# Attention output transposes moved into the probability-transpose PSUM banks, with the output product, next-step projection, rotation and residual add rescheduled around them

A Trainium2 kernel in raw Bass, reviewed for correctness before it was run.

## The reference

~~~python
import numpy as np
import jax
import jax.numpy as jnp
def _softmax(x, axis=-1):
    return jax.nn.softmax(x, axis=axis)
def _gelu(x):
    return jax.nn.gelu(x, approximate=True)
def _silu(x):
    return jax.nn.silu(x)
def _sigmoid(x):
    return jax.nn.sigmoid(x)
def _layernorm(x, axis=-1, eps=1e-05):
    m = jnp.mean(x, axis=axis, keepdims=True)
    v = jnp.var(x, axis=axis, keepdims=True)
    return (x - m) / jnp.sqrt(v + eps)
def _scatter_add(tgt, idx, src, axis=0):
    return tgt.at[idx].add(src)
def _segment_sum(src, seg, n):
    return jax.ops.segment_sum(src, seg, n)
kernel_name = 'mk_seq_preln_d1_jaxref_r8_9b32d2'
def setup_inputs(seed: int=0):
    np.random.seed(seed)
    _w = jnp.asarray
    def _L0_attn_setup():
        import jax, jax.numpy as jnp
        import numpy as np
        B, S, E = (2, 256, 256)
        H, KVH, D = (32, 8, 64)
        ROPE_THETA = 10000.0
        def apply_rope(t, pos):
            d = t.shape[-1]
            half = d // 2
            inv_freq = 1.0 / ROPE_THETA ** (jnp.arange(half, dtype=jnp.float32) / half)
            ang = pos[:, None].astype(jnp.float32) * inv_freq[None, :]
            cos = jnp.cos(ang)[None, None]
            sin = jnp.sin(ang)[None, None]
            t1, t2 = (t[..., :half], t[..., half:])
            return jnp.concatenate([t1 * cos - t2 * sin, t1 * sin + t2 * cos], axis=-1).astype(t.dtype)
        key = jax.random.key(seed)
        ks = jax.random.split(key, 5)
        sc = 1.0 / np.sqrt(E)
        return {'x': jax.random.normal(ks[0], (B, S, E), jnp.float32), 'Wq': jax.random.normal(ks[1], (E, H * D), jnp.float32) * sc, 'Wk': jax.random.normal(ks[2], (E, KVH * D), jnp.float32) * sc, 'Wv': jax.random.normal(ks[3], (E, KVH * D), jnp.float32) * sc, 'Wo': jax.random.normal(ks[4], (H * D, E), jnp.float32) * sc}
    _L0_attn_in = _L0_attn_setup()
    def _L0_ffn_setup():
        import jax, jax.numpy as jnp
        import numpy as np
        EPS = 1e-07
        def per_token_quant_int8(x, eps=EPS):
            absmax = jnp.max(jnp.abs(x), axis=-1, keepdims=True)
            scale = jnp.maximum(absmax, eps) / 127.0
            q = jnp.clip(jnp.round(x / scale), -128, 127).astype(jnp.int8)
            return (q, scale)
        key = jax.random.key(seed)
        k1, k2, k3, k4 = jax.random.split(key, 4)
        B, S, IN, OUT = (4, 512, 256, 256)
        x = jax.random.normal(k1, (B, S, IN), dtype=jnp.float32)
        weight = jax.random.randint(k2, (OUT, IN), -127, 128, dtype=jnp.int32).astype(jnp.int8)
        w_scale = jax.random.uniform(k3, (OUT, 1), dtype=jnp.float32) * 0.01 + 0.0001
        bias = jax.random.normal(k4, (OUT,), dtype=jnp.float32)
        return {'x': x, 'weight': weight, 'w_scale': w_scale, 'bias': bias}
    _L0_ffn_in = _L0_ffn_setup()
    _d = {'L0_attn_x': _L0_attn_in['x'], 'L0_attn_Wq': _L0_attn_in['Wq'], 'L0_attn_Wk': _L0_attn_in['Wk'], 'L0_attn_Wv': _L0_attn_in['Wv'], 'L0_attn_Wo': _L0_attn_in['Wo'], 'L0_ffn_weight': _L0_ffn_in['weight'], 'L0_ffn_w_scale': _L0_ffn_in['w_scale'], 'L0_ffn_bias': _L0_ffn_in['bias']}
    _x0 = _d['L0_attn_x']
    _d['L0_attn_x'] = jax.random.normal(jax.random.fold_in(jax.random.key(seed), 1), (4, 512, 256), dtype=_x0.dtype)
    del _x0
    return _d
def reference(L0_attn_x, L0_attn_Wq, L0_attn_Wk, L0_attn_Wv, L0_attn_Wo, L0_ffn_weight, L0_ffn_w_scale, L0_ffn_bias):
    def _L0_attn_ref(x, Wq, Wk, Wv, Wo):
        import jax, jax.numpy as jnp
        import numpy as np
        B, S, E = (2, 256, 256)
        H, KVH, D = (32, 8, 64)
        ROPE_THETA = 10000.0
        def apply_rope(t, pos):
            d = t.shape[-1]
            half = d // 2
            inv_freq = 1.0 / ROPE_THETA ** (jnp.arange(half, dtype=jnp.float32) / half)
            ang = pos[:, None].astype(jnp.float32) * inv_freq[None, :]
            cos = jnp.cos(ang)[None, None]
            sin = jnp.sin(ang)[None, None]
            t1, t2 = (t[..., :half], t[..., half:])
            return jnp.concatenate([t1 * cos - t2 * sin, t1 * sin + t2 * cos], axis=-1).astype(t.dtype)
        b, s, _ = x.shape
        g = H // KVH
        q = (x @ Wq).reshape(b, s, H, D).transpose(0, 2, 1, 3)
        k = (x @ Wk).reshape(b, s, KVH, D).transpose(0, 2, 1, 3)
        v = (x @ Wv).reshape(b, s, KVH, D).transpose(0, 2, 1, 3)
        pos = jnp.arange(s)
        q = apply_rope(q, pos)
        k = apply_rope(k, pos)
        k = jnp.repeat(k, g, axis=1)
        v = jnp.repeat(v, g, axis=1)
        scores = jnp.einsum('bhqd,bhkd->bhqk', q, k) / jnp.sqrt(jnp.float32(D))
        causal = jnp.tril(jnp.ones((s, s), dtype=bool))
        scores = jnp.where(causal[None, None], scores, jnp.finfo(x.dtype).min)
        attn = jax.nn.softmax(scores, axis=-1)
        out = jnp.einsum('bhqk,bhkd->bhqd', attn, v)
        out = out.transpose(0, 2, 1, 3).reshape(b, s, H * D)
        return out @ Wo
    def _L0_ffn_ref(x, weight, w_scale, bias):
        import jax, jax.numpy as jnp
        import numpy as np
        EPS = 1e-07
        def per_token_quant_int8(x, eps=EPS):
            absmax = jnp.max(jnp.abs(x), axis=-1, keepdims=True)
            scale = jnp.maximum(absmax, eps) / 127.0
            q = jnp.clip(jnp.round(x / scale), -128, 127).astype(jnp.int8)
            return (q, scale)
        q, in_scale = per_token_quant_int8(x)
        acc = jnp.einsum('bsk,nk->bsn', q, weight, preferred_element_type=jnp.int32)
        out = acc.astype(jnp.float32) * in_scale * w_scale[:, 0] + bias
        return out.astype(jnp.float16)
    x = L0_attn_x
    x = x + _L0_attn_ref(_layernorm(x, axis=-1), L0_attn_Wq, L0_attn_Wk, L0_attn_Wv, L0_attn_Wo)
    x = x + _L0_ffn_ref(_layernorm(x, axis=-1), L0_ffn_weight, L0_ffn_w_scale, L0_ffn_bias)
    return x
_drawn_inputs = setup_inputs
def setup_inputs(seed=0):
    import zlib
    import numpy as np
    out = dict(_drawn_inputs(seed))
    spreads = {}
    factors = {}
    for name, (base, spread) in spreads.items():
        noise = np.random.default_rng([zlib.crc32(name.encode()), seed]).standard_normal(out[name].shape)
        drawn = base * np.exp(spread * noise) if base else spread * noise
        out[name] = jnp.asarray(drawn.astype(out[name].dtype))
    for name, factor in factors.items():
        out[name] = (out[name] * factor).astype(out[name].dtype)
    return out
~~~

## The kernel before

This version passed the check below.

Parts that the change does not touch are left out, as marked.

~~~python
import numpy as np
import concourse.bass as bass
from concourse import mybir
from contextlib import ExitStack
BATCH, SEQ, EMB = 4, 512, 256
HEADS, KV_HEADS, HEAD_DIM = 32, 8, 64
GROUP_HEADS = HEADS // KV_HEADS
LN_EPS, QUANT_EPS, QUANT_MAX = 1e-5, 1e-7, 127.0
P = 128
TOK_TILES = BATCH * SEQ // P
Q_TILES = SEQ // P
K_TILES = EMB // P
STEPS = BATCH * KV_HEADS
UNITS = Q_TILES * GROUP_HEADS
PROJ_TILES = 3
KEYS = 2
GROUP_COLS = (GROUP_HEADS + 2) * HEAD_DIM
LAG = 3
ATTEND_LAG = 2
PROJECT_AT = {0: 0, 1: 1, 4: 2}
ROTATE_AT = {3: 0, 4: 1, 7: 2}
HIGH_AT = {6: 0, 7: 1, 10: 2}
MASKED = -3.0e38
PROB_SCALE = 2.0 ** 14
VALUE_SCALE = 2.0 ** 10
EXPONENT_BITS = 0x7F800000
LEAST_SUM = 1e-30
ROUND_MAGIC = 1.5 * 2.0 ** 23
HI, LO = 0, 1
WO_STAGES = 6
WO_CHUNKS = HEADS * HEAD_DIM // (2 * P)
LN_STEPS = 5
def attention_ffn_kernel(nc: bass.Bass, x: bass.AP, w_group: bass.AP, w_value: bass.AP, w_out: bass.AP,
                         ffn_weight: bass.AP, ffn_scale: bass.AP, ffn_bias: bass.AP,
                         cos_table: bass.AP, sin_table: bass.AP, out: bass.AP):
    f32, f32r, bf16, f16 = mybir.dt.float32, mybir.dt.float32r, mybir.dt.bfloat16, mybir.dt.float16
    ALU, ACT, AX = mybir.AluOpType, mybir.ActivationFunctionType, mybir.AxisListType
# ... lines 38 to 40 left out
    with ctx:
        def sb(name, shape, dt):
            return ctx.enter_context(nc.sbuf_tensor(name, shape, dt))
        def pb(name):
            return ctx.enter_context(nc.psum_tensor(name, [P, 512], f32))
        def sem(name):
            return ctx.enter_context(nc.semaphore(name))
        ident = sb("ident", [P, P], f32)
        ident_b = sb("ident_b", [P, P], bf16)
        mask = sb("mask", [P, P], bf16)
# ... lines 51 to 54 left out
        sin = sb("sin", [P, SEQ], f32)
        resid = sb("resid", [P, TOK_TILES, EMB], f32)
        xT = sb("xT", [P, 2, K_TILES, TOK_TILES * P], f32r)
        value = sb("value", [P, 2, TOK_TILES, KV_HEADS * HEAD_DIM], f16)
        wo = sb("wo", [P, 2, HEADS * HEAD_DIM // P, EMB], f32r)
        wv = sb("wv", [P, 2, K_TILES, KV_HEADS * HEAD_DIM], f32r)
        wg_raw = [sb(f"wg_raw{n}", [P, K_TILES, GROUP_COLS], f32) for n in range(2)]
        wg = [sb(f"wg{n}", [P, 2, K_TILES, GROUP_COLS], f32r) for n in range(2)]
        vg = [sb(f"vg{n}", [P, 2, Q_TILES, HEAD_DIM], f16) for n in range(2)]
        qT = [sb(f"qT{n}", [P, GROUP_HEADS, SEQ], f32r) for n in range(2)]
        kT = [sb(f"kT{n}", [P, 2, SEQ], f32r) for n in range(2)]
# ... lines 66 to 106 left out
        vg_loaded = [sem(f"vg_loaded{n}") for n in range(2)]
        wv_hi, wv_lo, wo_hi, wo_lo = sem("wv_hi"), sem("wv_lo"), sem("wo_hi"), sem("wo_lo")
        wg_hi, wg_lo = sem("wg_hi"), sem("wg_lo")
        stats_done, aggr_done, ln_step, root_done = sem("stats_done"), sem("aggr_done"), sem("ln_step"), sem("root_done")
        xn_ready, xn_turned, xT_hi, xT_lo = sem("xn_ready"), sem("xn_turned"), sem("xT_hi"), sem("xT_lo")
        v_done, v_hi, v_lo = sem("v_done"), sem("v_hi"), sem("v_lo")
        wv_step, wv_summed, pow_spread, pow_kept = sem("wv_step"), sem("wv_summed"), sem("pow_spread"), sem("pow_kept")
        proj_done, raw_kept = sem("proj_done"), sem("raw_kept")
        swapped = [sem(f"swapped{n}") for n in range(PROJ_TILES)]
        rope_first, rope_second, rope_done, hi_kept, lo_kept = sem("rope_first"), sem("rope_second"), sem("rope_done"), sem("hi_kept"), sem("lo_kept")
        q_placed = [sem(f"q_placed{n}") for n in range(2)]
        scores_done, max_done, exp_done = sem("scores_done"), sem("max_done"), sem("exp_done")
        turned, probT_hi, probT_lo, pv_done = sem("turned"), sem("probT_hi"), sem("probT_lo"), sem("pv_done")
        inv_done, o_normed, o_turned = sem("inv_done"), sem("o_normed"), sem("o_turned")
        oT_hi, oT_lo, wo_done, resid_added = sem("oT_hi"), sem("oT_lo"), sem("wo_done"), sem("resid_added")
        fw_cast, fw_turned, fwT_kept = sem("fw_cast"), sem("fw_turned"), sem("fwT_kept")
        amax_done, quant_step, q_ready, q_turned = sem("amax_done"), sem("quant_step"), sem("q_ready"), sem("q_turned")
        qT_kept, ffn_done, ffn_step, out_ready, stored = sem("qT_kept"), sem("ffn_done"), sem("ffn_step"), sem("out_ready"), sem("stored")
        block = ctx.enter_context(nc.Block())
        LAST = STEPS // 2 - 1
        def all_steps(eng, body):
            body(0, 0, True, False)
            body(0, 1, False, False)
            with eng.Fori(1, LAST) as it:
                body(it, 0, False, False)
                body(it, 1, False, False)
            body(LAST, 0, False, False)
            body(LAST, 1, False, True)
        def following(it, par):
            return (it, 1) if par == 0 else (it + 1, 0)
        def tile_no(it, par, j):
            return it * (2 * PROJ_TILES) + (PROJ_TILES * par + j), j, it * 2 + par
        def unit_no(it, par, u):
            return it * (2 * UNITS) + (par * UNITS + u)
        def part_no(it, par, v):
            return it * (2 * Q_TILES) + (par * Q_TILES + v)
        def query_part(it, par, v):
            if v >= 0:
                return it, par, v
            return (it - 1, 1, v + Q_TILES) if par == 0 else (it, 0, v + Q_TILES)
        def query_tile(v):
            return Q_TILES - 1 - v
        @block.sync
        def _(sp):
            for k in range(K_TILES):
                sp.dma_start(raw[k][:, :], w_value[k * P:(k + 1) * P, :]).then_inc(wv_loaded, 16)
            for b in range(BATCH):
                sp.dma_start(resid[:, b * Q_TILES:(b + 1) * Q_TILES, :],
                             x_tiles[:, b * Q_TILES:(b + 1) * Q_TILES, :]).then_inc(x_loaded, 16)
            sp.dma_start(cos[:, :], cos_table).then_inc(tables_loaded, 16)
            sp.dma_start(sin[:, :], sin_table).then_inc(tables_loaded, 16)
            sp.dma_start(fw_raw[:, :, :], ffn_weight.rearrange("(t p) k -> p t k", p=P)).then_inc(ffn_loaded, 16)
            sp.dma_start(fscale[:, :], ffn_scale.rearrange("n o -> o n").partition_broadcast(P)).then_inc(ffn_loaded, 16)
            sp.dma_start(fbias[:, :], ffn_bias.rearrange("(o n) -> o n", o=1).partition_broadcast(P)).then_inc(ffn_loaded, 16)
            for c in range(WO_CHUNKS):
                if c >= WO_STAGES:
                    sp.wait_ge(wo_lo, c - WO_STAGES + 1)
                sp.dma_start(wo_stage[c % WO_STAGES].rearrange("p (t n) -> p t n", n=EMB),
                             w_out[c * 2 * P:(c + 1) * 2 * P, :].rearrange("(t p) n -> p t n", p=P))\
                    .then_inc(wo_loaded[c % WO_STAGES], 16)
            def swap_halves(it, par, j):
                T, ring, _ = tile_no(it, par, j)
                sp.wait_ge(raw_kept, T + 1)
                for q in range(4):
                    o = q ^ 1
                    sp.dma_start(swp[ring][32 * q:32 * q + 32, :], raw[ring][32 * o:32 * o + 32, :])\
                        .then_inc(swapped[ring], 16)
            def place_queries(it, par, j):
                T, _, _ = tile_no(it, par, j)
# ... lines 176 to 186 left out
            projected(0, 0)
            def step(it, par, first, last):
                if not last:
                    projected(*following(it, par))
# ... lines 191 to 196 left out
        def _(pool):
# ... lines 198 to 204 left out
            def load_values(it, par):
# ... lines 206 to 209 left out
                if not (isinstance(it, int) and it == 0):
                    pool.wait_ge(pv_done, unit_no(it, par, -UNITS))
                for a in (HI, LO):
                    nc.gpsimd.dma_start(vg[par][:, a, :, :], value[:, a, bass.ds(b * Q_TILES, Q_TILES),
# ... lines 214 to 217 left out
            nc.gpsimd.memset(ones[:, :], 1.0).then_inc(const_ready, 1)
            nc.gpsimd.memset(ident[:, :], 0.0).then_inc(const_zeroed, 1)
            nc.gpsimd.memset(ident_b[:, :], 0.0).then_inc(const_zeroed, 1)
            nc.gpsimd.memset(mask[:, :], 0.0).then_inc(const_zeroed, 1)
# ... lines 222 to 228 left out
            def split_group_weights(it, par):
# ... lines 230 to 233 left out
                nc.gpsimd.tensor_tensor(wg[par][:, HI, :, :], wg_raw[par][:, :, :],
                                        zero[:, :].unsqueeze(2).broadcast_to([P, K_TILES, GROUP_COLS]),
                                        ALU.add).then_inc(wg_hi, 1)
                pool.wait_ge(wg_hi, t + 1)
                nc.gpsimd.tensor_tensor(wg[par][:, LO, :, :], wg_raw[par][:, :, :],
                                        wg[par][:, HI, :, :].bitcast(f32), ALU.subtract).then_inc(wg_lo, 1)
            for par in range(2):
                split_group_weights(0, par)
            def rotate_second(it, par, j):
                T, ring, use = tile_no(it, par, j)
                pool.wait_ge(swapped[ring], use * 64 + 64)
                nc.gpsimd.tensor_tensor(swp[ring][:, :], swp[ring][:, :], sin[:, :], ALU.mult).then_inc(rope_second, 1)
                pool.wait_ge(rope_second, T + 1)
                pool.wait_ge(rope_first, T + 1)
                nc.gpsimd.tensor_tensor(raw[ring][:, :], raw[ring][:, :], swp[ring][:, :], ALU.add).then_inc(rope_done, 1)
            def keep_low(it, par, j):
                T, ring, _ = tile_no(it, par, j)
                pool.wait_ge(hi_kept, T + 1)
                high, low = (kT[par][:, HI, :], kT[par][:, LO, :]) if j == KEYS else (q_hi[j], q_lo[j])
                nc.gpsimd.tensor_tensor(low, raw[ring][:, :], high.bitcast(f32), ALU.subtract).then_inc(lo_kept, 1)
            def rotate_and_split(it, par):
                rotate_second(it, par, 0)
# ... lines 256 to 262 left out
            load_values(0, 0)
            def step(it, par, first, last):
                more = not (isinstance(it, int) and it == LAST)
                if more:
# ... lines 267 to 274 left out
        def _(pe):
            def turn_xn(t):
# ... lines 277 to 282 left out
                last.then_inc(xn_turned, 1)
            def split_product(out_ap, left, right, n):
                for k in range(n):
                    for a, b in ((HI, HI), (HI, LO), (LO, HI)):
# ... lines 287 to 305 left out
            for g in range(KV_HEADS):
                for a in range(2):
                    last = nc.tensor.matmul(x_bank[HEAD_DIM * a:HEAD_DIM * (a + 1), g:g + 1],
                                            wv_pow[:, g * HEAD_DIM:(g + 1) * HEAD_DIM], ident[:, 0:1],
                                            start=True, stop=True)
            last.then_inc(pow_spread, 1)
# ... lines 312 to 317 left out
            for n in range(K_TILES):
                for k in range(K_TILES):
                    last = nc.tensor.transpose(o_bank[:, :].bitcast(bf16)[:, k * EMB + n * P:k * EMB + (n + 1) * P],
                                               fw_b[:, n, k * P:(k + 1) * P], ident_b[:, :])
            last.then_inc(fw_turned, 1)
            def project(it, par, j):
                b = (it * 2 + par) // KV_HEADS
                cols = slice(j * P, (j + 1) * P)
                if j == 0:
                    pe.wait_ge(wg_lo, it * 2 + (par + 1))
                split_product(x_bank[:, :],
                              lambda a, k: wg[par][:, a, k, cols],
                              lambda c, k: xT[:, c, k, bass.ds(b * SEQ, SEQ)], K_TILES).then_inc(proj_done, 1)
            def scores(it, par, u):
                i, h = query_tile(u // GROUP_HEADS), u % GROUP_HEADS
                U, n = unit_no(it, par, u), (i + 1) * P
                if not (isinstance(U, int) and U < 4):
                    pe.wait_ge(exp_done, U - 3)
                if u == 0:
                    pe.wait_ge(lo_kept, tile_no(it, par, KEYS)[0] + 1)
                if u in (0, 2):
                    pe.wait_ge(q_placed[h // 2], it * 128 + (64 * par + 64))
                bank, q = s_bank[(par * UNITS + u) % 4], qT[par][:, h, i * P:(i + 1) * P]
                nc.tensor.matmul(bank[:, 0:n], q, kT[par][:, HI, 0:n], start=True, stop=False)
                nc.tensor.matmul(bank[:, 0:n], q, kT[par][:, LO, 0:n], start=False, stop=False)
                nc.tensor.matmul(bank[:, i * P:n], ident_b[:, :], mask[:, :], start=False, stop=True)\
                    .then_inc(scores_done, 1)
            def turn(it, par, u):
                i, U, ring = query_tile(u // GROUP_HEADS), unit_no(it, par, u), u % 2
                pe.wait_ge(exp_done, U + 1)
                if not (isinstance(U, int) and U < 2):
                    pe.wait_ge(probT_lo, U - 1)
                for k in range(i + 1):
                    last = nc.tensor.transpose(t_bank[ring][:, k * P:(k + 1) * P],
                                               prob[ring][:, k * P:(k + 1) * P], ident[:, :])
                last.then_inc(turned, 1)
            def attend(it, par, u):
                h, U, ring, i = u % GROUP_HEADS, unit_no(it, par, u), u % 4, query_tile(u // GROUP_HEADS)
                pe.wait_ge(probT_lo, U + 1)
                if u == 0:
                    pe.wait_ge(vg_loaded[par], it * 32 + 32)
                if h == 0 and not (isinstance(U, int) and U == 0):
                    pe.wait_ge(o_normed, part_no(it, par, u // GROUP_HEADS))
                for k in range(i + 1):
                    for a, b in ((HI, HI), (HI, LO), (LO, HI)):
                        last = nc.tensor.matmul(o_bank[:, h * HEAD_DIM:(h + 1) * HEAD_DIM],
                                                probT[ring][:, a, k * P:(k + 1) * P], vg[par][:, b, k, :],
                                                start=(k == 0 and (a, b) == (HI, HI)),
                                                stop=(k == i and (a, b) == (LO, HI)))
                last.then_inc(pv_done, 1)
            def turn_output(it, par, v):
                J = part_no(it, par, v)
                pe.wait_ge(o_normed, J + 1)
                if not (isinstance(J, int) and J == 0):
                    pe.wait_ge(resid_added, J)
                for a in range(2):
                    last = nc.tensor.transpose(x_bank[:, a * P:(a + 1) * P], o_norm[:, a * P:(a + 1) * P], ident[:, :])
                last.then_inc(o_turned, 1)
            def out_product(it, par, v):
                g, J = (it * 2 + par) % KV_HEADS, part_no(it, par, v)
                pe.wait_ge(oT_lo, J + 1)
                split_product(x_bank[:, EMB:2 * EMB],
                              lambda a, k: oT[:, a, k * P:(k + 1) * P],
                              lambda c, k: wo[:, c, g * 2 + k, :], 2).then_inc(wo_done, 1)
            for j in range(PROJ_TILES):
                if j >= 1:
                    pe.wait_ge(raw_kept, j)
                project(0, 0, j)
            pe.wait_ge(xT_lo, TOK_TILES)
            for u in range(LAG):
                scores(0, 0, u)
            def step(it, par, first, last):
                nit, npar = following(it, par)
                T = it * 6 + (3 * par + 3)
                J = part_no(it, par, 0)
                for u in range(UNITS):
                    if u + LAG < UNITS:
                        scores(it, par, u + LAG)
                    elif not last:
                        scores(nit, npar, u + LAG - UNITS)
                    turn(it, par, u)
                    if u >= ATTEND_LAG:
                        attend(it, par, u - ATTEND_LAG)
                    elif not first:
                        attend(it - 1 if par == 0 else it, 1 - par, UNITS + u - ATTEND_LAG)
                    if u in PROJECT_AT and not last:
                        j = PROJECT_AT[u]
                        if j == 1 or first:
                            pe.wait_ge(raw_kept, T + j)
                        else:
                            pe.wait_ge(resid_added, J - 1 if j == 0 else J)
                        project(nit, npar, j)
                    if u % 4 == 2 and not (first and u == 2):
                        if u == 2 and not last:
                            pe.wait_ge(raw_kept, T + 2)
                        if u == 6 and not last:
                            pe.wait_ge(raw_kept, T + 3)
                        turn_output(*query_part(it, par, u // 4 - 1))
                    if u % 4 == 3 and not (first and u == 3):
                        if first and u == 7:
                            pe.wait_ge(wo_lo, WO_CHUNKS)
                        out_product(*query_part(it, par, u // 4 - 1))
            all_steps(pe, step)
            for u in range(UNITS - ATTEND_LAG, UNITS):
                attend(LAST, 1, u)
            turn_output(LAST, 1, Q_TILES - 1)
            out_product(LAST, 1, Q_TILES - 1)
            def turn_quant(t):
                pe.wait_ge(q_ready, t + 1)
                if t >= 2:
                    pe.wait_ge(qT_kept, t - 1)
                for k in range(K_TILES):
                    last = nc.tensor.transpose(t_bank[t % 2][:, :].bitcast(bf16)[:, k * P:(k + 1) * P],
                                               qi[t % 2][:, k * P:(k + 1) * P], ident_b[:, :])
                last.then_inc(q_turned, 1)
            def ffn_product(t):
                pe.wait_ge(qT_kept, t + 1)
                if t >= 4:
                    pe.wait_ge(ffn_step, 3 * (t - 4) + 1)
                for k in range(K_TILES):
                    last = nc.tensor.matmul(s_bank[t % 4][:, 0:EMB], qiT[t % 2][:, k, :], fwT[:, k, :],
                                            start=(k == 0), stop=(k == K_TILES - 1))
                last.then_inc(ffn_done, 1)
# ... lines 441 to 447 left out
        def _(act):
            for k in range(K_TILES):
                act.wait_ge(wv_step, K_TILES + 4 + k)
                nc.scalar.activation(wv[:, HI, k, :], raw[k][:, :], ACT.Copy).then_inc(wv_hi, 1)
            def keep_value(t):
                act.wait_ge(v_done, t + 1)
                nc.scalar.activation(value[:, HI, t, :], t_bank[t % 2][:, :], ACT.Copy).then_inc(v_hi, 1)
            def scale_wo(c):
                if c == 0:
                    act.wait_ge(pow_kept, 1)
                act.wait_ge(wo_loaded[c % WO_STAGES], 16 * (c // WO_STAGES) + 16)
                nc.scalar.activation(wo[:, HI, 2 * c:2 * c + 2, :].rearrange("p t n -> p (t n)"), wo_stage[c % WO_STAGES],
                                     ACT.Copy, scale=pow_rows[:, c:c + 1]).then_inc(wo_hi, 1)
            def root(n):
                act.wait_ge(ln_step, n)
                nc.scalar.activation(root_t[:, :], ve[:, :], ACT.Sqrt).then_inc(root_done, 1)
            root(1)
            for t in range(TOK_TILES):
                act.wait_ge(xn_turned, t + 1)
                nc.scalar.activation(xT[:, HI, :, t * P:(t + 1) * P],
                                     s_bank[t % 4][:, 0:EMB].rearrange("p (k n) -> p k n", k=K_TILES),
                                     ACT.Copy).then_inc(xT_hi, 1)
                if t >= 1:
                    keep_value(t - 1)
# ... lines 472 to 474 left out
            act.wait_ge(fw_turned, 1)
            nc.scalar.activation(fwT[:, :, :].rearrange("p k n -> p (k n)"), o_bank[:, :].bitcast(bf16)[:, 0:2 * EMB],
                                 ACT.Copy).then_inc(fwT_kept, 1)
            def keep_raw(it, par, j):
                T, ring, _ = tile_no(it, par, j)
                act.wait_ge(proj_done, T + 1)
                if not (isinstance(T, int) and T < PROJ_TILES):
                    act.wait_ge(lo_kept, T - 2)
                nc.scalar.activation(raw[ring][:, :], x_bank[:, :], ACT.Copy,
                                     scale=(1.0 if j == KEYS else HEAD_DIM ** -0.5)).then_inc(raw_kept, 1)
            def keep_high(it, par, j):
                T, ring, _ = tile_no(it, par, j)
                act.wait_ge(rope_done, T + 1)
                if not (isinstance(it, int) and it == 0):
                    act.wait_ge(scores_done, unit_no(it, par, -UNITS))
                if j < KEYS and not (isinstance(T, int) and T < PROJ_TILES):
                    act.wait_ge(q_placed[j], it * 128 + 64 * par)
                dst = kT[par][:, HI, :] if j == KEYS else q_hi[j]
                nc.scalar.activation(dst, raw[ring][:, :], ACT.Copy).then_inc(hi_kept, 1)
            def exponentials(it, par, u):
                U, n = unit_no(it, par, u), (query_tile(u // GROUP_HEADS) + 1) * P
                slot = par * UNITS + u
                act.wait_ge(max_done, U + 1)
                if not (isinstance(U, int) and U < 2):
                    act.wait_ge(turned, U - 1)
                nc.scalar.activation(prob[u % 2][:, 0:n], s_bank[slot % 4][:, 0:n], ACT.Exp,
                                     bias=neg_max[:, slot % 4:slot % 4 + 1],
                                     accum_out=row_sum[:, slot:slot + 1]).then_inc(exp_done, 1)
            def keep_probT(it, par, u):
                U, n = unit_no(it, par, u), (query_tile(u // GROUP_HEADS) + 1) * P
                act.wait_ge(turned, U + 1)
                if not (isinstance(U, int) and U < 4):
                    act.wait_ge(pv_done, U - 3)
                nc.scalar.activation(probT[u % 4][:, HI, 0:n], t_bank[u % 2][:, 0:n], ACT.Copy,
                                     scale=PROB_SCALE).then_inc(probT_hi, 1)
            def keep_oT(it, par, v):
                J = part_no(it, par, v)
                act.wait_ge(o_turned, J + 1)
                if not (isinstance(J, int) and J == 0):
                    act.wait_ge(wo_done, J)
                nc.scalar.activation(oT[:, HI, :], x_bank[:, 0:EMB], ACT.Copy).then_inc(oT_hi, 1)
            for j in range(PROJ_TILES):
                keep_raw(0, 0, j)
                if j >= 1:
                    keep_high(0, 0, j - 1)
            keep_high(0, 0, 2)
            act.wait_ge(wo_lo, WO_CHUNKS)
            for u in range(LAG - 1):
                exponentials(0, 0, u)
            def step(it, par, first, last):
                nit, npar = following(it, par)
                for u in range(UNITS):
                    keep_probT(it, par, u)
                    if u + LAG - 1 < UNITS:
                        exponentials(it, par, u + LAG - 1)
                    elif not last:
                        exponentials(nit, npar, u + LAG - 1 - UNITS)
                    if u in PROJECT_AT and not last:
                        keep_raw(nit, npar, PROJECT_AT[u])
                    if u in HIGH_AT and not last:
                        keep_high(nit, npar, HIGH_AT[u])
                    if u % 4 == 2 and not (first and u == 2):
                        keep_oT(*query_part(it, par, u // 4 - 1))
            all_steps(act, step)
            keep_oT(LAST, 1, Q_TILES - 1)
            root(2 + LN_STEPS)
            for t in range(TOK_TILES):
# ... lines 542 to 544 left out
                nc.scalar.activation(qiT[t % 2][:, :, :].rearrange("p k n -> p (k n)"),
                                     t_bank[t % 2][:, :].bitcast(bf16)[:, 0:EMB], ACT.Copy).then_inc(qT_kept, 1)
        @block.vector
        def _(dve):
            def normaliser(n):
                nc.vector.tensor_scalar(ve[:, :], mean_var[:, :, 1], LN_EPS, None, ALU.add).then_inc(ln_step, 1)
                dve.wait_ge(root_done, n + 1)
                at = n * (LN_STEPS + 1) + 1
                for out_ap, fn in (
                    (tmp, lambda o: nc.vector.reciprocal(o, root_t[:, :])),
                    (tmp, lambda o: nc.vector.tensor_tensor(o, tmp[:, :], ve[:, :], ALU.mult)),
                    (tmp, lambda o: nc.vector.tensor_tensor(o, tmp[:, :], root_t[:, :], ALU.add)),
                    (tmp, lambda o: nc.vector.tensor_scalar(o, tmp[:, :], 0.5, None, ALU.mult)),
                    (rstd, lambda o: nc.vector.reciprocal(o, tmp[:, :])),
# ... lines 559 to 587 left out
            dve.wait_ge(pow_spread, 1)
            nc.vector.tensor_copy(pow_rows[:, :], x_bank[:, 0:KV_HEADS]).then_inc(pow_kept, 1)
            statistics(0)
            def value_low(t):
# ... lines 592 to 594 left out
            def wo_low(c):
                dve.wait_ge(wo_hi, c + 1)
                nc.vector.scalar_tensor_tensor(out=wo[:, LO, 2 * c:2 * c + 2, :].rearrange("p t n -> p (t n)"),
                                               in0=wo_stage[c % WO_STAGES], scalar=pow_rows[:, c:c + 1],
                                               in1=wo[:, HI, 2 * c:2 * c + 2, :].rearrange("p t n -> p (t n)").bitcast(f32),
                                               op0=ALU.mult, op1=ALU.subtract).then_inc(wo_lo, 1)
            def normalise(t):
                if t >= 2:
# ... lines 603 to 607 left out
            for k in range(K_TILES):
                dve.wait_ge(wv_hi, k + 1)
                nc.vector.tensor_tensor(wv[:, LO, k, :], raw[k][:, :], wv[:, HI, k, :].bitcast(f32),
                                        ALU.subtract).then_inc(wv_lo, 1)
            for t in range(TOK_TILES):
                dve.wait_ge(xT_hi, t + 1)
                cols = slice(t * P, (t + 1) * P)
                nc.vector.tensor_tensor(xT[:, LO, :, cols],
                                        s_bank[t % 4][:, 0:EMB].rearrange("p (k n) -> p k n", k=K_TILES),
                                        xT[:, HI, :, cols].bitcast(f32), ALU.subtract).then_inc(xT_lo, 1)
                if t + 2 < TOK_TILES:
                    normalise(t + 2)
                if t >= 1:
                    value_low(t - 1)
                if t % 2 == 1:
                    wo_low(t // 2)
            value_low(TOK_TILES - 1)
            dve.wait_ge(ffn_loaded, 48)
            nc.vector.tensor_copy(fw_b[:, :, :], fw_raw[:, :, :].bitcast(mybir.dt.int8)).then_inc(fw_cast, 1)
            dve.wait_ge(tables_loaded, 32)
            def rotate_first(it, par, j):
                T, ring, use = tile_no(it, par, j)
                dve.wait_ge(swapped[ring], use * 64 + 64)
                nc.vector.tensor_tensor(raw[ring][:, :], raw[ring][:, :], cos[:, :], ALU.mult).then_inc(rope_first, 1)
            def keep_probT_low(it, par, u):
                U, n = unit_no(it, par, u), (query_tile(u // GROUP_HEADS) + 1) * P
                dve.wait_ge(probT_hi, U + 1)
                nc.vector.scalar_tensor_tensor(out=probT[u % 4][:, LO, 0:n], in0=t_bank[u % 2][:, 0:n], scalar=PROB_SCALE,
                                               in1=probT[u % 4][:, HI, 0:n], op0=ALU.mult, op1=ALU.subtract)\
                    .then_inc(probT_lo, 1)
            def maxima(it, par, u):
                U, slot, n = unit_no(it, par, u), (par * UNITS + u) % 4, (query_tile(u // GROUP_HEADS) + 1) * P
                dve.wait_ge(scores_done, U + 1)
                nc.vector.tensor_reduce(neg_max[:, slot:slot + 1], s_bank[slot][:, 0:n], AX.X, ALU.max,
                                        negate=True).then_inc(max_done, 1)
            def normalise_output(it, par, v):
                J = part_no(it, par, v)
                at = par * UNITS + v * GROUP_HEADS
                dve.wait_ge(pv_done, J * GROUP_HEADS + GROUP_HEADS)
                if not (isinstance(J, int) and J == 0):
                    dve.wait_ge(o_normed, J)
                nc.vector.reciprocal(row_inv[:, :], row_sum[:, at:at + GROUP_HEADS]).then_inc(inv_done, 1)
                dve.wait_ge(inv_done, J + 1)
                if not (isinstance(J, int) and J == 0):
                    dve.wait_ge(o_turned, J)
                heads = lambda ap: ap.rearrange("p (h d) -> p h d", d=HEAD_DIM)
                nc.vector.scalar_tensor_tensor(out=heads(o_norm[:, :]), in0=heads(o_bank[:, 0:GROUP_HEADS * HEAD_DIM]),
                                               scalar=1.0 / (PROB_SCALE * VALUE_SCALE),
                                               in1=row_inv[:, :].unsqueeze(2).broadcast_to([P, GROUP_HEADS, HEAD_DIM]),
                                               op0=ALU.mult, op1=ALU.mult).then_inc(o_normed, 1)
            def keep_oT_low(it, par, v):
                J = part_no(it, par, v)
                dve.wait_ge(oT_hi, J + 1)
                nc.vector.tensor_tensor(oT[:, LO, :], x_bank[:, 0:EMB], oT[:, HI, :].bitcast(f32),
                                        ALU.subtract).then_inc(oT_lo, 1)
            def add_product(it, par, v):
                J = part_no(it, par, v)
                b = (it * 2 + par) // KV_HEADS
                dve.wait_ge(wo_done, J + 1)
                if not (isinstance(J, int) and J == 0):
                    dve.wait_ge(resid_added, J)
                tile = resid[:, bass.ds(b * Q_TILES + query_tile(v), 1), :].rearrange("p o n -> p (o n)")
                nc.vector.tensor_tensor(tile, x_bank[:, EMB:2 * EMB], tile, ALU.add).then_inc(resid_added, 1)
            for j in range(PROJ_TILES):
                rotate_first(0, 0, j)
            for u in range(LAG):
                maxima(0, 0, u)
            def step(it, par, first, last):
                nit, npar = following(it, par)
                for u in range(UNITS):
                    if u % 4 == 0 and not (first and u < 8):
                        add_product(*query_part(it, par, u // 4 - 2))
                    if u + LAG < UNITS:
                        maxima(it, par, u + LAG)
                    elif not last:
                        maxima(nit, npar, u + LAG - UNITS)
                    if u % 4 == 3 and not (first and u == 3):
                        keep_oT_low(*query_part(it, par, u // 4 - 1))
                    if u % 4 == 1 and not (first and u == 1):
                        normalise_output(*query_part(it, par, u // 4 - 1))
                    keep_probT_low(it, par, u)
                    if u in ROTATE_AT and not last:
                        rotate_first(nit, npar, ROTATE_AT[u])
            all_steps(dve, step)
            add_product(LAST, 1, Q_TILES - 2)
            normalise_output(LAST, 1, Q_TILES - 1)
            keep_oT_low(LAST, 1, Q_TILES - 1)
            add_product(LAST, 1, Q_TILES - 1)
            dve.wait_ge(resid_added, STEPS * Q_TILES)
            statistics(1)
            for t in range(TOK_TILES):
# ... lines 699 to 710 left out
            def quantise(t):
# ... lines 712 to 717 left out
                nc.vector.tensor_scalar(qb, qa, -QUANT_MAX - 1.0, ROUND_MAGIC,
                                        ALU.max, ALU.add).then_inc(quant_step, 1)
                dve.wait_ge(quant_step, at + 2)
                if t >= 2:
# ... lines 722 to 724 left out
            def finish(t):
# ... lines 726 to 732 left out
                if t >= 1:
                    dve.wait_ge(out_ready, t)
                nc.vector.tensor_tensor(ffn16[:, :], scaled, fbias[:, :], ALU.add).then_inc(ffn_step, 2)
                dve.wait_ge(ffn_step, 3 * t + 3)
                nc.vector.tensor_tensor(resid[:, t, :], resid[:, t, :], ffn16[:, :], ALU.add).then_inc(out_ready, 1)
            quantise(0)
            quantise(1)
# ... lines 740 to 743 left out
_OUTS = [((BATCH, SEQ, EMB), "float32")]
# ... lines 745 to 751 left out
def kernel(**inputs):
# ... lines 753 to 764 left out
    for name, v in ins:
        arrays[f"in_{name}"] = v
        args.append(nc.dram_tensor(f"in_{name}", v.shape, mybir.dt.from_np(v.dtype), kind="ExternalInput").ap())
    for i, (shape, dtype) in enumerate(_OUTS):
        args.append(nc.dram_tensor(f"out_{i}", shape, mybir.dt.from_np(np.dtype(dtype)), kind="ExternalOutput").ap())
# ... lines 770 to 773 left out
~~~

## The change

The change takes the transposes of the normalised attention output out of `x_bank` and threads them through the two `t_bank` banks used for the probability transposes. `x_bank` is then shared only by the next step's projection and the output product. `unit_bank` and `output_bank` keep the two banks strictly alternating, with one output transpose slotted in after every third unit of a group of four. The output product moves one unit later, and the projection, rotation and high-part copies move two units later, so that the tensor engine waits less on the other engines.

~~~diff
--- before.py
+++ after.py
@@ -16,11 +16,11 @@
 KEYS = 2
 GROUP_COLS = (GROUP_HEADS + 2) * HEAD_DIM
 LAG = 3
 ATTEND_LAG = 2
-PROJECT_AT = {0: 0, 1: 1, 4: 2}
-ROTATE_AT = {3: 0, 4: 1, 7: 2}
-HIGH_AT = {6: 0, 7: 1, 10: 2}
+PROJECT_AT = {2: 0, 3: 1, 6: 2}
+ROTATE_AT = {5: 0, 6: 1, 9: 2}
+HIGH_AT = {8: 0, 9: 1, 12: 2}
 MASKED = -3.0e38
 PROB_SCALE = 2.0 ** 14
 VALUE_SCALE = 2.0 ** 10
 EXPONENT_BITS = 0x7F800000
@@ -145,8 +145,12 @@
                 return it, par, v
             return (it - 1, 1, v + Q_TILES) if par == 0 else (it, 0, v + Q_TILES)
         def query_tile(v):
             return Q_TILES - 1 - v
+        def unit_bank(u):
+            return t_bank[(u + (u + 1) // 4) % 2]
+        def output_bank(v):
+            return t_bank[v % 2]
         @block.sync
         def _(sp):
             for k in range(K_TILES):
                 sp.dma_start(raw[k][:, :], w_value[k * P:(k + 1) * P, :]).then_inc(wv_loaded, 16)
@@ -345,11 +349,14 @@
             def turn(it, par, u):
                 i, U, ring = query_tile(u // GROUP_HEADS), unit_no(it, par, u), u % 2
                 pe.wait_ge(exp_done, U + 1)
                 if not (isinstance(U, int) and U < 2):
-                    pe.wait_ge(probT_lo, U - 1)
+                    if u % 4:
+                        pe.wait_ge(probT_lo, U if u % 4 == 3 else U - 1)
+                    elif not (isinstance(U, int) and U == 4):
+                        pe.wait_ge(oT_lo, part_no(it, par, u // 4) - 1)
                 for k in range(i + 1):
-                    last = nc.tensor.transpose(t_bank[ring][:, k * P:(k + 1) * P],
+                    last = nc.tensor.transpose(unit_bank(u)[:, k * P:(k + 1) * P],
                                                prob[ring][:, k * P:(k + 1) * P], ident[:, :])
                 last.then_inc(turned, 1)
             def attend(it, par, u):
                 h, U, ring, i = u % GROUP_HEADS, unit_no(it, par, u), u % 4, query_tile(u // GROUP_HEADS)
@@ -365,19 +372,17 @@
                                                 start=(k == 0 and (a, b) == (HI, HI)),
                                                 stop=(k == i and (a, b) == (LO, HI)))
                 last.then_inc(pv_done, 1)
             def turn_output(it, par, v):
-                J = part_no(it, par, v)
-                pe.wait_ge(o_normed, J + 1)
-                if not (isinstance(J, int) and J == 0):
-                    pe.wait_ge(resid_added, J)
+                pe.wait_ge(probT_lo, unit_no(it, par, 4 * v + 6))
+                pe.wait_ge(o_normed, part_no(it, par, v) + 1)
                 for a in range(2):
-                    last = nc.tensor.transpose(x_bank[:, a * P:(a + 1) * P], o_norm[:, a * P:(a + 1) * P], ident[:, :])
+                    last = nc.tensor.transpose(output_bank(v)[:, a * P:(a + 1) * P], o_norm[:, a * P:(a + 1) * P], ident[:, :])
                 last.then_inc(o_turned, 1)
             def out_product(it, par, v):
                 g, J = (it * 2 + par) % KV_HEADS, part_no(it, par, v)
                 pe.wait_ge(oT_lo, J + 1)
-                split_product(x_bank[:, EMB:2 * EMB],
+                split_product(x_bank[:, 0:EMB],
                               lambda a, k: oT[:, a, k * P:(k + 1) * P],
                               lambda c, k: wo[:, c, g * 2 + k, :], 2).then_inc(wo_done, 1)
             for j in range(PROJ_TILES):
                 if j >= 1:
@@ -395,33 +400,37 @@
                         scores(it, par, u + LAG)
                     elif not last:
                         scores(nit, npar, u + LAG - UNITS)
                     turn(it, par, u)
-                    if u >= ATTEND_LAG:
-                        attend(it, par, u - ATTEND_LAG)
-                    elif not first:
-                        attend(it - 1 if par == 0 else it, 1 - par, UNITS + u - ATTEND_LAG)
                     if u in PROJECT_AT and not last:
                         j = PROJECT_AT[u]
                         if j == 1 or first:
                             pe.wait_ge(raw_kept, T + j)
                         else:
                             pe.wait_ge(resid_added, J - 1 if j == 0 else J)
                         project(nit, npar, j)
+                    if u % 4 == 0 and not (first and u < 8):
+                        if u in (4, 8) and not last:
+                            pe.wait_ge(raw_kept, T + (2 if u == 4 else 3))
+                        else:
+                            pe.wait_ge(resid_added, J + (u // 4 - 2))
+                        if first and u == 8:
+                            pe.wait_ge(wo_lo, WO_CHUNKS)
+                        out_product(*query_part(it, par, u // 4 - 2))
+                    attended = u - ATTEND_LAG
+                    if attended >= 0:
+                        attend(it, par, attended)
+                    elif not first:
+                        attend(it - 1 if par == 0 else it, 1 - par, attended + UNITS)
                     if u % 4 == 2 and not (first and u == 2):
-                        if u == 2 and not last:
-                            pe.wait_ge(raw_kept, T + 2)
-                        if u == 6 and not last:
-                            pe.wait_ge(raw_kept, T + 3)
                         turn_output(*query_part(it, par, u // 4 - 1))
-                    if u % 4 == 3 and not (first and u == 3):
-                        if first and u == 7:
-                            pe.wait_ge(wo_lo, WO_CHUNKS)
-                        out_product(*query_part(it, par, u // 4 - 1))
             all_steps(pe, step)
             for u in range(UNITS - ATTEND_LAG, UNITS):
                 attend(LAST, 1, u)
+            pe.wait_ge(resid_added, STEPS * Q_TILES - 2)
+            out_product(LAST, 1, Q_TILES - 2)
             turn_output(LAST, 1, Q_TILES - 1)
+            pe.wait_ge(resid_added, STEPS * Q_TILES - 1)
             out_product(LAST, 1, Q_TILES - 1)
             def turn_quant(t):
                 pe.wait_ge(q_ready, t + 1)
                 if t >= 2:
@@ -504,16 +513,16 @@
                 U, n = unit_no(it, par, u), (query_tile(u // GROUP_HEADS) + 1) * P
                 act.wait_ge(turned, U + 1)
                 if not (isinstance(U, int) and U < 4):
                     act.wait_ge(pv_done, U - 3)
-                nc.scalar.activation(probT[u % 4][:, HI, 0:n], t_bank[u % 2][:, 0:n], ACT.Copy,
+                nc.scalar.activation(probT[u % 4][:, HI, 0:n], unit_bank(u)[:, 0:n], ACT.Copy,
                                      scale=PROB_SCALE).then_inc(probT_hi, 1)
             def keep_oT(it, par, v):
                 J = part_no(it, par, v)
                 act.wait_ge(o_turned, J + 1)
                 if not (isinstance(J, int) and J == 0):
                     act.wait_ge(wo_done, J)
-                nc.scalar.activation(oT[:, HI, :], x_bank[:, 0:EMB], ACT.Copy).then_inc(oT_hi, 1)
+                nc.scalar.activation(oT[:, HI, :], output_bank(v)[:, 0:EMB], ACT.Copy).then_inc(oT_hi, 1)
             for j in range(PROJ_TILES):
                 keep_raw(0, 0, j)
                 if j >= 1:
                     keep_high(0, 0, j - 1)
@@ -631,9 +640,9 @@
                 nc.vector.tensor_tensor(raw[ring][:, :], raw[ring][:, :], cos[:, :], ALU.mult).then_inc(rope_first, 1)
             def keep_probT_low(it, par, u):
                 U, n = unit_no(it, par, u), (query_tile(u // GROUP_HEADS) + 1) * P
                 dve.wait_ge(probT_hi, U + 1)
-                nc.vector.scalar_tensor_tensor(out=probT[u % 4][:, LO, 0:n], in0=t_bank[u % 2][:, 0:n], scalar=PROB_SCALE,
+                nc.vector.scalar_tensor_tensor(out=probT[u % 4][:, LO, 0:n], in0=unit_bank(u)[:, 0:n], scalar=PROB_SCALE,
                                                in1=probT[u % 4][:, HI, 0:n], op0=ALU.mult, op1=ALU.subtract)\
                     .then_inc(probT_lo, 1)
             def maxima(it, par, u):
                 U, slot, n = unit_no(it, par, u), (par * UNITS + u) % 4, (query_tile(u // GROUP_HEADS) + 1) * P
@@ -657,26 +666,26 @@
                                                op0=ALU.mult, op1=ALU.mult).then_inc(o_normed, 1)
             def keep_oT_low(it, par, v):
                 J = part_no(it, par, v)
                 dve.wait_ge(oT_hi, J + 1)
-                nc.vector.tensor_tensor(oT[:, LO, :], x_bank[:, 0:EMB], oT[:, HI, :].bitcast(f32),
+                nc.vector.tensor_tensor(oT[:, LO, :], output_bank(v)[:, 0:EMB], oT[:, HI, :].bitcast(f32),
                                         ALU.subtract).then_inc(oT_lo, 1)
             def add_product(it, par, v):
                 J = part_no(it, par, v)
                 b = (it * 2 + par) // KV_HEADS
                 dve.wait_ge(wo_done, J + 1)
                 if not (isinstance(J, int) and J == 0):
                     dve.wait_ge(resid_added, J)
                 tile = resid[:, bass.ds(b * Q_TILES + query_tile(v), 1), :].rearrange("p o n -> p (o n)")
-                nc.vector.tensor_tensor(tile, x_bank[:, EMB:2 * EMB], tile, ALU.add).then_inc(resid_added, 1)
+                nc.vector.tensor_tensor(tile, x_bank[:, 0:EMB], tile, ALU.add).then_inc(resid_added, 1)
             for j in range(PROJ_TILES):
                 rotate_first(0, 0, j)
             for u in range(LAG):
                 maxima(0, 0, u)
             def step(it, par, first, last):
                 nit, npar = following(it, par)
                 for u in range(UNITS):
-                    if u % 4 == 0 and not (first and u < 8):
+                    if u % 4 == 1 and not (first and u < 8):
                         add_product(*query_part(it, par, u // 4 - 2))
                     if u + LAG < UNITS:
                         maxima(it, par, u + LAG)
                     elif not last:
~~~

## The check

The check is the build for the chip, then a run in the instruction-level simulator with its race detector on. The run must end, and the outputs must be finite and agree with the reference within bounds. The ways it can end:

A. it passes
B. a data race: two accesses to the same memory (SBUF, PSUM or DRAM) that nothing orders, a PSUM bank conflict among them
C. a semaphore race: a wait that different increments can meet, or an increment or clear that is not ordered with a wait and can change what the wait sees
D. deadlock or hang: instructions wait on each other for ever, whether the build finds the cycle, the simulator stops, or the run times out
E. NaN or inf turns up in an output or on the way
F. wrong values: finite, but they differ from the reference by more than the check allows
G. a read of memory that was never written or still holds another tile's data, or an access out of bounds
H. the build refuses the kernel: no space, an operand or instruction that the hardware rules do not allow, or a check of the builder such as low-precision accumulation
I. the chip stops the program with an error

## The review, before the run

**`t_bank` alternation.** `unit_bank` gives 0,1,0,0,1,0,1,1,0,1,0,0,1,0,1,1 for u = 0..15. Output transposes land after u = 2, 6, 10, 14 in banks 1, 0, 1, 0. The merged order is 0,1,0,(1),0,1,0,1,(0),1,0,1,0,(1),0,1,0,1,(0),1, which alternates and returns to 0 at the next step. Each write must therefore wait for the use two places earlier.
- u%4 of 1 or 2: the earlier use is unit U-2, so `probT_lo >= U-1`. Correct.
- u%4 of 3: the earlier use is U-1, so `probT_lo >= U`. Correct.
- u%4 of 0: the earlier use is an output transpose, so `oT_lo >= part_no(u//4) - 1`. Correct. U == 4 has no such transpose and is covered by the wait at U == 3.
- Output transpose: the earlier use is the unit at u = 4v+5, so `probT_lo >= unit_no(4v+6)`. Correct inside the loop. For v = 3 called from the next step, it equals that step's U at u = 2.

ACT reads before DVE on each bank through `probT_hi` and `oT_hi`, so the two never read one bank together.

**`x_bank`.**
- Output products at u = 4 and 8 wait `raw_kept` T+2 and T+3, which cover projections 1 and 2.
- Those at u = 0 and 12 wait `resid_added` J-2 and J+1, the preceding adds.
- Projection 0 at u = 2 waits J-1, which DVE reaches at u = 1.
- Projection 2 at u = 6 waits J, reached at u = 5.
- The `last` branch gives J-2, J-1, J, J+1. All are right, and all are reachable.

**`oT`.** `keep_oT` waits `wo_done >= J`. The product it needs is issued two units earlier on PE, so there is no cycle.

**First step.** Projections wait `raw_kept` 3, 4, 5. The product at u = 8 waits `raw_kept` 6 and `wo_lo` 8. `add_product` starts at u = 9. No blocked order was found.

**Rotation and split.** The keys' high copy moves to ACT u = 12 and next-step scores start at PE u = 13, guarded by `lo_kept` and `q_placed`. This is tight but ordered.

**Numerics and shapes.** Operands keep their shapes and dtypes. The output product is now alone in columns 0:256 of its bank when it starts.

**The tail (least trusted).** After `all_steps`, PE calls `turn_output(LAST, 1, Q_TILES - 1)`. That function now begins with `pe.wait_ge(probT_lo, unit_no(it, par, 4 * v + 6))`.
- STEPS = 32, so LAST = 15. UNITS = 16 and v = 3.
- The target is 15*32 + 16 + 18 = 514.
- In the code shown, `probT_lo` is incremented only by `keep_probT_low`, once per unit. That is 32*16 = 512 increments over the whole run.

Inside the loop, part 3 is always turned from u = 2 of the following step, so two further units exist and the formula holds. After the last step no such units exist, and the function has no guard for that call. PE would wait for 514 with the semaphore stopped at 512.

The rest follows from that:
- `o_turned` stays at 127, so ACT's `keep_oT(LAST, 1, 3)` waits for 128.
- DVE finishes `add_product(LAST, 1, 2)` and `normalise_output`, then `keep_oT_low` waits for `oT_hi` 128.
- The FFN phase is never reached.

The preceding tail calls do complete: `resid_added` reaches 126, and `out_product(LAST, 1, 2)` finds `oT_lo` at 127.

No unordered access was found on the way to that point, so nothing should be reported before the hang.

Chances: A 2%, B 3%, C 1%, D 91%, E 0.5%, F 1%, G 0.5%, H 0.5%, I 0.5%.
Forecast: D

## The result

The version deadlocked.

~~~text
DeadlockException: Deadlock detected!
simulate(): machine quiescent with 6 timeline(s) still parked — deadlock:
  core 0 I-249: parked on SemWait { wait: SyncWait { sync_type: semaphore, id: 173, ant_name: Some("out_ready"), wait_mode: sem_ge_imm, wait_value: Some(1), wait_reg: None }, receive_overhead_ns: 0 }
  core 0 I-3189: parked on SemWait { wait: SyncWait { sync_type: semaphore, id: 154, ant_name: Some("probT_lo"), wait_mode: sem_ge_imm, wait_value: Some(514), wait_reg: None }, receive_overhead_ns: 12 }
  core 0 I-4310: parked on SemWait { wait: SyncWait { sync_type: semaphore, id: 158, ant_name: Some("o_turned"), wait_mode: sem_ge_imm, wait_value: Some(128), wait_reg: None }, receive_overhead_ns: 4 }
  core 0 I-5466: parked on SemWait { wait: SyncWait { sync_type: semaphore, id: 159, ant_name: Some("oT_hi"), wait_mode: sem_ge_imm, wait_value: Some(128), wait_reg: None }, receive_overhead_ns: 7 }
  core 0 I-5468: parked on DeviceAcquire { device: Engine { engine: DVE, component: WAIT_STAGE }, role: OTHER, parts: DeviceParts { mask: 65535, mode: 0 } }
  core 0 I-5834: parked on SemWait { wait: SyncWait { sync_type: semaphore, id: 96, ant_name: Some("barrier_Pool_Activation_PE_DVE_SP_gather"), wait_mode: sem_ge_imm, wait_value: Some(4), wait_reg: None }, receive_overhead_ns: 8 }
  The program has branches, so an instruction said to be still to come may never run.
  Core 0: PE is stuck at I-3189 (EventSemaphore, just before kernel.py:379): probT_lo (Sem154) is 512 and must be >= 514. Everything found on this core that adds to it has run; DVE I-5455 (TensorScalarPtr, kernel.py:644) is the last in program order.
  Core 0: SP is stuck at I-249 (DMACopy, kernel.py:198): out_ready (Sem173) is 0 and must be >= 1. DVE I-5608 (TensorTensor, kernel.py:746) would add 1, but comes 88 instructions after I-5466, where DVE is stuck; 15 more instructions would add to it.
  Core 0: PL is stuck at I-5834 (EventSemaphore, just after kernel.py:257): barrier_Pool_Activation_PE_DVE_SP_gather (Sem96) is 0 and must be >= 4. ACT I-5825 (Drain, just after kernel.py:554) would add 1, but comes 35 instructions after I-4310, where ACT is stuck; 3 more instructions would add to it.
  Core 0: DVE is stuck at I-5466 (TensorTensor, kernel.py:670): oT_hi (Sem159) is 127 and must be >= 128. ACT I-4311 (Activation, kernel.py:524) would add 1, but comes 1 instruction after I-4310, where ACT is stuck.
[cut]
~~~

## The repair

A later version passed the same check. Against the failing version:

~~~diff
--- before.py
+++ after.py
@@ -367,19 +367,20 @@
                     pe.wait_ge(o_normed, part_no(it, par, u // GROUP_HEADS))
                 for k in range(i + 1):
                     for a, b in ((HI, HI), (HI, LO), (LO, HI)):
                         last = nc.tensor.matmul(o_bank[:, h * HEAD_DIM:(h + 1) * HEAD_DIM],
                                                 probT[ring][:, a, k * P:(k + 1) * P], vg[par][:, b, k, :],
                                                 start=(k == 0 and (a, b) == (HI, HI)),
                                                 stop=(k == i and (a, b) == (LO, HI)))
                 last.then_inc(pv_done, 1)
             def turn_output(it, par, v):
-                pe.wait_ge(probT_lo, unit_no(it, par, 4 * v + 6))
+                at_end = isinstance(it, int) and (it, par, v) == (LAST, 1, Q_TILES - 1)
+                pe.wait_ge(probT_lo, unit_no(it, par, UNITS if at_end else 4 * v + 6))
                 pe.wait_ge(o_normed, part_no(it, par, v) + 1)
                 for a in range(2):
                     last = nc.tensor.transpose(output_bank(v)[:, a * P:(a + 1) * P], o_norm[:, a * P:(a + 1) * P], ident[:, :])
                 last.then_inc(o_turned, 1)
             def out_product(it, par, v):
                 g, J = (it * 2 + par) % KV_HEADS, part_no(it, par, v)
                 pe.wait_ge(oT_lo, J + 1)
                 split_product(x_bank[:, 0:EMB],
                               lambda a, k: oT[:, a, k * P:(k + 1) * P],
~~~

## Why

**The fault.** `turn_output` gained `pe.wait_ge(probT_lo, unit_no(it, par, 4 * v + 6))`. The target counts the units up to and including the last one that uses the same `t_bank` bank before the output transpose. The transpose of part v is issued after the probability transpose at u = 4v + 6, and the previous user of its bank is the unit at u = 4v + 5. So `probT_lo >= unit_no(4v + 6)` is the right count wherever two more units follow the part.

For v = 3 the target is `unit_no(it, par, 18)`, two past the step's 16 units. Inside the loop this call is made at u = 2 of the following step, so those two units exist.

After `all_steps(pe, step)` the same function is called once more, as `turn_output(LAST, 1, Q_TILES - 1)`. There is no following step:
- STEPS is 32, so LAST is 15.
- The target is 15 * 32 + 16 + 18 = 514.
- `keep_probT_low` adds one to `probT_lo` per unit, 32 * 16 = 512 in all.

**How the message comes about.**
1. On PE the tail runs in order: the last attends, `out_product(LAST, 1, Q_TILES - 2)`, then this wait. PE parks with "probT_lo (Sem154) is 512 and must be >= 514". The tool adds "Everything found on this core that adds to it has run".
2. On ACT, `keep_oT(LAST, 1, Q_TILES - 1)` follows the loop and waits for `o_turned` 128. The transpose that would add it comes after PE's parked wait.
3. On DVE, `keep_oT_low(LAST, 1, Q_TILES - 1)` waits for `oT_hi` 128, which is at 127. The copy that adds it is the instruction after ACT's parked wait.
4. SP waits for `out_ready`, whose increments come later on DVE. Pool waits at the closing barrier.

This is not a cycle of engines. PE waits for increments that no instruction makes, and the others queue behind it.

**The repair.** Both changed lines do the work. `at_end` picks out exactly the tail call. Inside the Fori `it` is not an integer, and in the unrolled last step the calls reach only part 3 of the previous step and parts 0 to 2 of the last. For that one call the target becomes `unit_no(LAST, 1, UNITS)` = 480 + 32 = 512, and every other call keeps its formula.

**Cure or silence.** It is a cure. Without the two extra units, the last user of bank 1 before this transpose is the unit at u = 15, since `unit_bank(15)` and `output_bank(3)` are both `t_bank[1]`. A count of 512 says that DVE has finished reading that unit, so the bank is free. The lower target matches the real order at the end. The version with this change passed the same check, so nothing else in the change had to be altered for it.

**Not settled.** The 512 wait may be redundant. `attend(LAST, 1, 15)` has already waited for `probT_lo` 512 earlier on PE. Dropping the wait for the tail call would then be an equal repair, but that is not run. What the repair does for speed is not shown either.

## On a chip

It would hang on a chip too: by the code, no instruction ever raises `probT_lo` past 512, so PE's wait for 514 can never be met. The Trainium skill's "Debugging Trainium Hangs" lists an unsatisfiable set of semaphore waits among the causes of kernel-level hangs, ended by the execution timeout; no chip run is shown.

## The review in hindsight

The review was right in both letter and cause. What decided it was testing the new formula at the one call outside the loop, `turn_output(LAST, 1, Q_TILES - 1)`, against the total supply. It set "15*32 + 16 + 18 = 514" beside "32*16 = 512 increments over the whole run", and the tool printed the same two numbers.

It also derived the formula's meaning first. It said that inside the loop "part 3 is always turned from u = 2 of the following step", which explains why every earlier trip works and only the tail does not. Its account of the followers held as well: `o_turned` and `oT_hi` both awaited at 128, the FFN phase unreached. The later pass with only the wait target altered agrees with its finding that the rest of the schedule is ordered.

## What to carry to other kernels

When a wait target is written as a position in a pipelined loop, evaluate it for every call, above all the calls in the drain after the last trip, and compare it with the total number of increments. An offset that reaches into the next trip's work has no one to satisfy it after the last trip. In the drain, recompute which accesses, on every engine, last used the buffer and check that the wait covers them, as the repair's 512 in place of 514 does.
